# A change to a kernel

A Trainium2 kernel in raw Bass. Each change is traced through the code before it is run; then its result is given, and at the end why.

## The inputs

From the reference program:

~~~python
kernel_name = 'mk_perceiver_d2_seqx_r8_e2c65c'
~~~

The reference program's inputs, by name, type and shape:

~~~text
x: float32 [4, 128, 128]
ctx_1024: float32 [4, 2048, 128]
L0_xattn_Wq: float32 [128, 128]
L0_xattn_bq: float32 [128]
L0_xattn_Wk: float32 [128, 128]
L0_xattn_bk: float32 [128]
L0_xattn_Wv: float32 [128, 128]
L0_xattn_bv: float32 [128]
L0_xattn_Wo: float32 [128, 128]
L0_xattn_bo: float32 [128]
L0_attn_W_in: float32 [128, 512]
L0_attn_conv_w: float32 [256, 1, 4]
L0_attn_conv_b: float32 [256]
L0_attn_W_x: float32 [256, 40]
L0_attn_W_dt: float32 [8, 256]
L0_attn_b_dt: float32 [256]
L0_attn_A_log: float32 [256, 16]
L0_attn_D: float32 [256]
L0_attn_W_out: float32 [256, 128]
L0_ffn_w_gate: float32 [512, 128]
L0_ffn_w_up: float32 [512, 128]
L0_ffn_w_down: float32 [128, 512]
L1_xattn_Wg: float32 [128, 128]
L1_xattn_bg: float32 [128]
L1_xattn_Wo: float32 [128, 128]
L1_xattn_bo: float32 [128]
L1_attn_w_qkv: float32 [384, 128]
L1_attn_w_proj: float32 [128, 128]
L1_attn_b_proj: float32 [128]
L1_attn_rel_bias_table: float32 [32, 16]
L1_ffn_W1: float32 [512, 128]
L1_ffn_b1: float32 [512]
L1_ffn_W2: float32 [128, 512]
L1_ffn_b2: float32 [128]
~~~

## The kernel

This version passes the check below. Parts that the changes do not touch are left out, as marked.

~~~python
from contextlib import ExitStack
import concourse.bass as bass
from concourse import mybir
ALU = mybir.AluOpType
ACT = mybir.ActivationFunctionType
F32 = mybir.dt.float32
BF16 = mybir.dt.bfloat16
AX = mybir.AxisListType.X
P = 128
NB = 4
D = 128
T = NB * P
NH, HD = 16, 8
HG = 4
NG = NH // HG
# ... lines 16 to 18 left out
NS = 16
DTR = 8
# ... lines 21 to 24 left out
NBUCKET = 32
# ... lines 26 to 29 left out
INV255 = 1.0 / 255.0
INV127 = 1.0 / 127.0
BC = 2 * NS
DBC = 3 * BC + DTR
EARLY = [("x", T), ("ident", P), ("wqT", D), ("wkT", D), ("wvT", D)]
COLS = [("bq", 1), ("bk", 1), ("bv", 1), ("head_mask", HG), ("conv_b", DH), ("b_dt", DH), ("d_skip", DH),
        ("a_log", DH * NS), ("b1", IC), ("bg", 1), ("one_hot", BC), ("woT", D), ("head_rows", D)]
LATE = [("w_in", 4 * P), ("w_x", DH * DBC), ("w_dt", DH * P), ("w_out", DH * D), ("w_gateT", INNER),
# ... lines 38 to 44 stand in the diff
def due(ph, t, stage):
    at = t - STAGES[ph][stage]
# ... lines 47 to 53 stand in the diff
def places(fields):
    at, out = 0, {}
    for name, width in fields:
        out[name] = (at, at + width)
        at += width
    return out, at
def two_layers(nc, early, cols, late, rows, ctx_T, taps, ctx, out):
    st = ExitStack()
    with st:
        def sb(name, shape, dt=F32):
            return st.enter_context(nc.sbuf_tensor(name, shape, dt))
# ... lines 65 to 77 left out
        def L(name):
            return late_sb[:, la[name][0]:la[name][1]]
        def row(name):
            return rows_sb[:, ROWS.index(name), :]
        ident = E("ident")
        ctx_T_sb = sb("ctx_T_sb", [P, NB, NC, P])
        ctx_sb = sb("ctx_sb", [P, NB, NC, D])
        bias_vec = sb("bias_vec", [NH, 2 * P])
        REL = 2 * P - 1
        bias_dram = nc.dram_tensor("bias_scratch", (NH, P * (REL + 2)), F32)
# ... lines 88 to 93 left out
        rstd = sb("rstd", [P, NB])
# ... lines 95 to 100 left out
        one_hot_b = sb("one_hot_b", [P, BC], BF16)
# ... lines 102 to 104 left out
        neg_max = sb("neg_max", [P, 4, HG])
        probs = sb("probs", [P, 4, HG, P])
# ... lines 107 to 111 left out
        def turn(branch, shape, dt=F32, at=None):
# ... lines 113 to 116 left out
            at = used.get(branch, 0) if at is None else at
# ... lines 118 to 125 left out
            return flat.rearrange(f"p ({' '.join(names)}) -> p {' '.join(names)}", **dict(zip(names, shape)))
        decay = turn("ssm", [NDA, T])
        wz = turn("heads", [2, HG, NG, HG, HD], at=used["ssm"])
        u = turn("ssm", [DH, T])
        gate = turn("ssm", [DH, T])
        bc_parts = sb("bc_parts", [3 * BC, T], BF16)
# ... lines 132 to 140 left out
        dt_low = turn("ssm", [T])
# ... lines 142 to 149 left out
        w_red = sb("w_red", [P, 5])
# ... lines 151 to 153 left out
        q_heads = turn("heads", [HG, T], at=8960)
        probs_T = turn("heads", [2 * NG, HG, P])
# ... lines 156 to 185 left out
        sums = sb("sums", [P, NB])
# ... lines 187 to 191 left out
        rel_bias = turn("gated", [NH, P])
# ... lines 193 to 204 left out
        bank = [st.enter_context(nc.psum_tensor(f"bank{i}", [P, 512], F32)) for i in range(8)]
# ... lines 206 to 222 left out
        def copied(w):
            name = "turned_act" if by_act(w) else "turned_dve"
            return S[name], copies(w + 1)[name]
        def turned_xn(n, b):
            at = bank[[4 if b % 2 else 7, 6, 5 + b % 2, 7 if b == 3 else b][n]]
            return at[:, 3 * P:4 * P] if n == 1 else at[:, b * P:b * P + P]
        def turned_xq(b):
# ... lines 230 to 236 stand in the diff
            hid hq hqT hqT_sb down g_ps g_sb g_scores c_gate_ps c_gate row_max shift p2 p2T p2T_sb mix mix_sb
            fin ext ext_ps ext_row rng z_inv z_out xnT_all xq8 hid_ps hid_sb h_round h_clip h_q h_q_last down8""".split()
        S = {n: sem("s_" + n) for n in names}
        ctx_T_in = [sem(f"s_ctx_T_in{b}") for b in range(NB)]
        ctx_T_rest_in = sem("s_ctx_T_rest_in")
        ctx_in = [sem(f"s_ctx_in{b}") for b in range(NB)]
        def done(ins, name):
            return ins.then_inc(S[name], 1)
        block = st.enter_context(nc.Block())
        @block.sync
        def _(sp_):
# ... lines 248 to 259 left out
            sp_.wait_ge(S["bias_sb"], 1)
            sp_.wait_ge(S["state"], 2)
            skewed = bass.AP(bias_dram, 0, [[P * (REL + 2), NH], [REL + 2, P], [1, REL]])
            sp_.dma_start(skewed, bias_vec[:, None, 0:REL].to_broadcast([NH, P, REL])).then_inc(S["bias_out"], 16)
            sp_.wait_ge(S["bias_out"], 16)
            sp_.wait_ge(S["x_ready"], 3 * NB)
            by_query = bass.AP(bias_dram, P - 1, [[REL + 1, P], [P * (REL + 2), NH], [1, P]])
# ... lines 267 to 272 left out
        def _(pool):
# ... lines 274 to 279 left out
            link(pool.memset(wz[:, :, :, :, :, :].rearrange("p i j g k d -> p (i j g k d)"), 0.0))
# ... lines 281 to 284 left out
            for i, name in enumerate(("wkT", "wvT")):
                for j in range(HG):
                    done(pool.tensor_copy(wz[:, i, j, :, j, :],
                                          E(name).rearrange("p (g k d) -> p g k d", g=NG, k=HG)[:, :, j, :]), "wz")
            def add_bias(i, name):
# ... lines 290 to 294 left out
                done(pool.tensor_tensor(xb[:, :, :], X[i], row(name)[:, None, :].to_broadcast([P, NB, D]), ALU.add),
                     "xb_ready")
# ... lines 297 to 302 left out
            for j in range(CONV):
                done(pool.tensor_tensor(w_tap[:, j, :], L("w_in")[:, 0:DH * P], w_tap[:, j, :], ALU.mult), "w_tap")
            pool.wait_ge(S["w_scaled"], 1)
            def quantise_weight(i):
# ... lines 307 to 309 left out
                link(pool.tensor_scalar(w_tmp[:, :], L(w_names[i]), w_inv[:, i:i + 1], ROUND, ALU.mult, ALU.add))
                link(pool.tensor_scalar(w_tmp[:, :], w_tmp[:, :], ROUND + top_q, ROUND - top_q, ALU.min, ALU.max))
                done(pool.tensor_scalar(wq[i][:, :], w_tmp[:, :], -ROUND, 1.0, ALU.add, ALU.mult), "w_quant")
# ... lines 313 to 316 left out
            done(pool.tensor_tensor(delta[:, 1, :], du[:, 1, :], sp[:, 1, 1, :], ALU.add), "delta_rest")
            pool.wait_ge(S["delta_rest"], 1)
            pool.wait_ge(S["u"], DH * len(SSM_GROUPS))
# ... lines 320 to 331 left out
            for t in range(4 * NB):
                w = 4 * NB + t
                pool.wait_ge(S["neg_max"], w + 1)
                pool.wait_ge(S["probs_T_ps"], w - 3)
                done(pool.tensor_tensor(probs[:, w % 4], neg_max[:, w % 4, :, None].to_broadcast([P, HG, P]),
# ... lines 337 to 339 left out
        def _(act):
# ... lines 341 to 345 left out
            def rsqrt_var(i, b):
                act.wait_ge(S["ln_mv"], NB * i + b + 1)
                link(act.activation(lnv[:, b:b + 1], mv[:, b, 1:2], ACT.Ln, bias=eps_col[:, :]))
                done(act.activation(rstd[:, b:b + 1], lnv[:, b:b + 1], ACT.Exp, scale=-0.5), "ln_rstd")
            def copy_xn_T(n, b):
# ... lines 351 to 354 left out
                done(act.activation(dst, turned_xn(n, b), ACT.Copy), "xnT_sb")
            def keys(v):
                act.wait_ge(S["kv_ps"], 2 * v + 2 if v else 1)
                done(act.activation(k_T[:, v * P:v * P + P], bank[6][:, 0:P], ACT.Identity, bias=C("bk")), "k_sb")
            def values(v):
                act.wait_ge(S["kv_ps"], 2 * v + 2)
                if v:
                    act.wait_ge(S["v_tok_ps"], v)
                done(act.activation(v_T[:, :], bank[6][:, P:2 * P], ACT.Identity, bias=C("bv")), "vT_sb")
            def channel_inputs(i):
                b0, b1, conv_at, _ = SSM_GROUPS[i]
                n = (b1 - b0) * P
                for hf in range(DH):
                    shared = conv_at[0][0] == conv_at[1][0]
                    act.wait_ge(S["conv_ps"], DH * i + (DH if shared else hf + 1))
                    at, col = conv_at[hf]
                    done(act.activation(u[:, hf, b0 * P:b1 * P], bank[at][:, col:col + n], ACT.Silu,
                                        bias=C("conv_b", hf)), "u")
            def gates(i):
                b0, b1, _, (gate_bank, at) = SSM_GROUPS[i]
                n = (b1 - b0) * P
                act.wait_ge(S["gates_ps"], i + 1)
                done(act.activation(gate[:, :, b0 * P:b1 * P],
                                    bank[gate_bank][:, at:at + DH * n].rearrange("p (h t) -> p h t", h=DH),
                                    ACT.Silu), "gate_sb")
            def self_keys(b0, b1):
                act.wait_ge(S["kv_ps"], 2 * NB + (1 if b1 < NB else 2))
                src = bank[6 if b1 < NB else 5][:, b0 * P:b1 * P]
                done(act.activation(k_T[:, b0 * P:b1 * P], src, ACT.Copy), "k_sb")
            def copy_probs(w):
                act.wait_ge(S["probs_T_ps"], w + 1)
                if w // NG >= 2:
                    act.wait_ge(S["sums_ps"], w // NG - 1)
                done(act.activation(probs_T[:, w % (2 * NG)].rearrange("p h k -> p (h k)"), turned_bank(w)[:, :],
                                    ACT.Copy), "turned_act")
            def exponentials(w):
                own = probs[:, w % 4].rearrange("p h k -> p (h k)")
                if w >= 4 * NB:
                    act.wait_ge(S["less_pool"], w - 4 * NB + 1)
                    done(act.activation(own, own, ACT.Exp), "probs")
                elif w % NG >= LESS_BY_DVE:
                    act.wait_ge(S["less_dve"], (NG - LESS_BY_DVE) * (w // NG) + w % NG - LESS_BY_DVE + 1)
                    done(act.activation(own, own, ACT.Exp), "probs")
                else:
                    act.wait_ge(S["neg_max"], w + 1)
                    if w >= 4:
                        act.wait_ge(S["probs_T_ps"], w - 3)
                    for j in range(HG):
                        ins = act.activation(probs[:, w % 4, j, :], bank[w % NG][:, j * P:j * P + P], ACT.Exp,
                                             bias=neg_max[:, w % 4, j:j + 1])
                    done(ins, "probs")
            def sum_weights(i):
# ... lines 407 to 409 left out
                done(act.activation(w_tmp[:, :], L(w_names[i]), ACT.Abs, accum_out=w_red[:, i:i + 1]), "w_red_act")
            def inverse(v):
# ... lines 412 to 415 left out
                done(act.activation(inv_T[:, :], inv_T[:, :], ACT.Exp, scale=-1.0), "inv_sum")
            def first_attention():
                for t in range(STEPS[0]):
# ... lines 419 to 434 left out
                    if due(0, t, "inverse") is not None:
                        inverse(due(0, t, "inverse"))
                    if due(0, t, "rstd") is not None:
                        rsqrt_var(1, due(0, t, "rstd"))
                        if due(0, t, "rstd") == NB - 1:
                            act.preload_act_table_set("silu_and_others")
                    if due(0, t, "turn") is not None:
                        copy_xn_T(1, due(0, t, "turn"))
            def second_attention():
                for t in range(STEPS[1]):
                    w = 4 * NB + t
                    exponentials(w)
                    if due(1, t, "inverse") is not None:
                        inverse(NB + due(1, t, "inverse"))
                    if t >= 1 and by_act(w - 1):
                        copy_probs(w - 1)
                    if due(1, t, "rstd") is not None:
                        rsqrt_var(5, due(1, t, "rstd"))
                    if t == 4:
                        self_keys(NB - 1, NB)
            def constants():
                done(act.activation(one_hot_b[:, :], C("one_hot", 0, BC), ACT.Copy), "consts")
                done(act.activation(ident_b[:, :], ident, ACT.Copy), "consts")
                done(act.activation(ident_255[:, :], ident[0:2 * IC, 0:2 * IC], ACT.Copy, scale=INV255), "consts")
            def rates():
                a_rates = a_neg[:, :, :].rearrange("p a n -> p (a n)")
                link(act.activation(a_rates, C("a_log", 0, DH * NS), ACT.Exp))
                done(act.activation(a_rates, a_rates, ACT.Copy, scale=-1.0), "a_neg")
# ... lines 463 to 468 left out
            rsqrt_var(0, 2)
            copy_xn_T(0, 1)
            rsqrt_var(0, 3)
            act.wait_ge(S["cols_in"], 16)
            keys(0)
            copy_xn_T(0, 2)
            copy_xn_T(0, 3)
# ... lines 476 to 490 stand in the diff
                done(act.activation(sp[:, hf, 0, :], bank[4 + hf][:, :], ACT.Abs, bias=C("b_dt", hf)), "sp_abs")
            for hf in range(DH):
                act.wait_ge(S["sp_abs"], hf + 1)
                link(act.activation(sp[:, hf, 2, :], sp[:, hf, 0, :], ACT.Exp, scale=-1.0))
                done(act.activation(sp[:, hf, 1, :], sp[:, hf, 2, :], ACT.Ln, bias=1.0), "sp_exp")
            def copy_c(n):
                act.wait_ge(S["c_ps"], n + 1)
                if n >= 2:
                    act.wait_ge(S["read"], DH * (n - 1))
                done(act.activation(c_sb[:, n % 2, :], bank[2][:, :], ACT.Copy), "c_sb")
            def copy_du_T(hf):
                act.wait_ge(S["duT"], hf + 1)
                done(act.activation(du_T[:, :, hf, :], bank[1][:, :].rearrange("p (b c) -> p b c", b=NB), ACT.Copy),
                     "duT_sb")
            def scale_du(n):
# ... lines 506 to 511 left out
                for b in range(NB):
                    ins = act.activation(du_B[:, b].rearrange("p h c -> p (h c)"), du_T[:, b].rearrange("p h c -> p (h c)"),
                                         ACT.Copy, scale=b_tok[:, b, n:n + 1])
                done(ins, "du_B")
            act.wait_ge(S["a_neg"], 1)
            for k in range(NS * DH):
# ... lines 518 to 526 left out
                done(act.activation(dst, src, ACT.Exp, scale=a_neg[:, hf, n:n + 1]), "decay")
                if k == 0:
                    copy_c(0)
                    act.wait_ge(S["b_tok_ps"], 1)
                    done(act.activation(b_tok[:, :, :].rearrange("p b n -> p (b n)"), bank[5][:, 0:NB * NS], ACT.Copy),
# ... lines 532 to 539 left out
            for b in range(NB):
                act.wait_ge(S["q_mul"], b // 2 + 1)
                done(act.activation(q_rnd[:, b, :], xn[:, b, :], ACT.Identity, scale=q_mul[:, b:b + 1],
                                    bias=round_col[:, :]), "q_rnd")
            def copy_xq_T(b):
                act.wait_ge(S["xqT"], b + 1)
                done(act.activation(xq_T[:, b * P:b * P + P], turned_xq(b), ACT.Copy), "xqT_sb")
            def silu(b):
                act.wait_ge(S["q_gate"], 1)
                act.wait_ge(S["gate_ps"], b + 1)
                done(act.activation(sw[:, b, :], bank[1 + b % 2][:, :], ACT.Silu, scale=q_gate[:, b:b + 1]), "silu")
            def round_hidden(b):
                act.wait_ge(S["h_mul"], b // 2 + 1)
                done(act.activation(h_rnd[:, b, :], hid[:, b, :], ACT.Identity, scale=h_mul[:, b:b + 1],
                                    bias=round_col[:, :]), "h_rnd")
            def copy_hq_T(b):
                act.wait_ge(S["hqT"], b + 1)
                done(act.activation(hq_T[:, b].rearrange("p c t -> p (c t)"),
                                    bank[5 + b % 2][:, 0:256].bitcast(BF16), ACT.Copy), "hqT_sb")
# ... lines 559 to 575 left out
            def copy_g(b):
                act.wait_ge(S["g_ps"], b + 1)
                done(act.activation(g_T[:, b * P:b * P + P], bank[4 + b % 2][:, b * P:b * P + P], ACT.Copy),
# ... lines 579 to 591 left out
            def copy_mix(b):
# ... lines 593 to 595 left out
                done(act.activation(mix_T[:, b % 2, :], bank[6][:, (b % 2) * P:(b % 2) * P + P], ACT.Copy), "mix_sb")
# ... lines 597 to 616 left out
            inverse(2 * NB - 1)
            rsqrt_var(5, 3)
            act.preload_act_table_set("gelu_and_others")
            for b in (2, 3):
                act.wait_ge(S["xn"], 5 * NB + b + 1)
                done(act.activation(X[5][:, b, :], late_proj(b), ACT.Copy), "x_ready")
            act.wait_ge(S["z_out"], 1)
            for c in range(IC):
                act.wait_ge(S["hid_ps"], c + 1)
                done(act.activation(h_T[:, c, :], bank[c][:, :], ACT.Gelu, scale=zs[:, 0, 5:6],
                                    bias=C("b1", c)), "hid_sb")
            act.wait_ge(S["z_inv"], 2)
            for c in range(IC - 1):
                done(act.activation(h_r1[:, c, :], h_T[:, c, :], ACT.Identity, scale=zs[:, 1, 1:2], bias=round_col[:, :]),
# ... lines 631 to 637 left out
        def _(dve):
# ... lines 639 to 654 left out
            def normed(i, b):
                dve.wait_ge(S["ln_rstd"], NB * i + b + 1)
                done(dve.tensor_scalar(xn[:, b, :], X[i][:, b, :], mv[:, b, 0:1], rstd[:, b:b + 1],
                                       ALU.subtract, ALU.mult), "xn")
            def place_values(b, src):
                own = bass.AP(v_heads, b * HG * NG * HG * HD,
                              [[NB * HG * NG * HG * HD, P], [(NG * HG + 1) * HD, HG], [HG * HD, NG], [1, HD]])
                return dve.tensor_copy(own, src.rearrange("p (g j d) -> p j g d", g=NG, j=HG))
            def keys_values(v):
                dve.wait_ge(S["v_tok_ps"], v + 1)
                done(place_values(v, bank[6][:, 2 * P:3 * P]), "v_sb")
            def reduce_weight(i):
                dve.wait_ge(S["late_in"], 16)
# ... lines 668 to 675 stand in the diff
            def weight_inverses():
                dve.wait_ge(S["w_all"], 1)
                link(dve.tensor_scalar(w_scale[:, 3:5], bank[0][:, 8:10], INV127, 1e-8, ALU.mult, ALU.max))
                done(dve.reciprocal(w_inv[:, :], w_scale[:, :]), "w_scaled")
            def queries(ph, b):
                dve.wait_ge(S["q_ps"], (2 if b else 1) if ph == 0 else 3 + b // (NB - 1))
                dve.wait_ge(S["cols_in"], 16)
                cols = slice(b * P, b * P + P)
# ... lines 684 to 686 left out
                if ph == 0:
                    ins = dve.scalar_tensor_tensor(q_heads[:, :, cols], q, C("bq"), mask, ALU.add, ALU.mult)
                else:
                    ins = dve.tensor_tensor(q_heads[:, :, cols], q, mask, ALU.mult)
                done(ins, "q_heads")
            def copy_probs(w):
                dve.wait_ge(S["probs_T_ps"], w + 1)
# ... lines 694 to 697 left out
            def scaled(v):
                dve.wait_ge(S["inv_sum"], v + 1)
                if v >= 2:
                    dve.wait_ge(S["proj"], v - 1)
                done(dve.tensor_tensor(attn_T[:, v % 2, :], heads_bank(v)[:, 0:P], inv_T[:, :], ALU.mult), "attn")
            def maxima(w):
                dve.wait_ge(S["scores"], w // NG + 1)
                if w >= 4:
                    dve.wait_ge(S["probs"], w - 3)
                done(dve.tensor_reduce(neg_max[:, w % 4, :], bank[w % NG][:, :].rearrange("p (h k) -> p h k", h=HG),
                                       AX, ALU.max, negate=True), "neg_max")
            def less_maxima(w):
                dve.wait_ge(S["neg_max"], w + 1)
                if w >= 4:
                    dve.wait_ge(S["probs_T_ps"], w - 3)
                done(dve.tensor_tensor(probs[:, w % 4], bank[w % NG][:, :].rearrange("p (h k) -> p h k", h=HG),
                                       neg_max[:, w % 4, :, None].to_broadcast([P, HG, P]), ALU.add), "less_dve")
            def biased_maxima(w):
                t, g = w % (4 * NB), w % NG
                dve.wait_ge(S["scores"], w // NG + 1)
# ... lines 718 to 720 left out
                for j in range(HG):
                    ins = dve.tensor_tensor_reduce(neg_biased[:, t % 4, j, :], bank[g][:, j * P:j * P + P],
                                                   rel_bias[:, HG * g + j, :], -1.0, HIGHEST,
                                                   ALU.add, ALU.min, neg_max[:, w % 4, j:j + 1])
                done(ins, "neg_max")
# ... lines 726 to 729 left out
            def project_add(i_out, ph, b):
                v = ph * NB + b
                dve.wait_ge(S["proj"], v + 1)
                dve.wait_ge(S["xb_ready"], 1 if ph == 0 else 3)
                done(dve.tensor_tensor(X[i_out][:, b, :], heads_bank(v)[:, 2 * P:3 * P], xb[:, b, :], ALU.add), "x_ready")
                moments(i_out, b)
            def first_attention():
                for t in range(STEPS[0]):
                    b, g = t // NG, t % NG
                    if g == 0 and b < NB:
                        for i in range(NG):
# ... lines 741 to 746 stand in the diff
                        keys_values(0)
                    if t == 3 or g == 2 and 0 < b < NB - 1:
                        keys_values(b + 1)
                    if g in (1, 3) and b < NB:
# ... lines 751 to 760 stand in the diff
                        normed(1, due(0, t, "norm"))
                    if t in (11, 15):
                        reduce_weight(3 if t == 11 else 4)
                    if t == 18:
                        weight_inverses()
            def second_attention():
                for t in range(STEPS[1]):
# ... lines 768 to 771 left out
                    if t in (2, 3):
                        dve.wait_ge(S["v_ps"], 1)
                        for i in range(2):
                            i += 2 * (t - 2)
                            done(place_values(i, bank[7][:, i * P:i * P + P]), "v_sb")
                    if t in (3, 5):
                        queries(1, (3, 5).index(t) + 2)
                    if due(1, t, "scale") is not None:
                        scaled(NB + due(1, t, "scale"))
                    if due(1, t, "add") is not None:
                        project_add(5, 1, due(1, t, "add"))
                    if due(1, t, "norm") is not None:
                        normed(5, due(1, t, "norm"))
                        token_extremes(due(1, t, "norm"))
# ... lines 786 to 791 left out
            def affine_step(i):
                z = zs[:, i, :]
                link(dve.tensor_scalar(z[:, 0:1], rng[:, i, 0:1], rng[:, i, 1:2], 1e-8, ALU.add, ALU.max))
                done(dve.reciprocal(z[:, 1:2], z[:, 0:1]), "z_inv")
                dve.wait_ge(S["z_inv"], i + 1)
            def affine_bounds(i, w):
# ... lines 798 to 801 left out
                link(dve.tensor_scalar(z[:, 2:3], z[:, 7:8], ROUND, ROUND, ALU.add, ALU.max))
                link(dve.tensor_scalar(z[:, 6:7], z[:, 2:3], ROUND + 255.0, -1.0, ALU.min, ALU.mult))
                mark(dve.tensor_scalar(z[:, 3:4], z[:, 6:7], 2.0 * ROUND, None, ALU.add))
                link(dve.tensor_scalar(z[:, 4:5], z[:, 6:7], 2.0 * ROUND, 255.0, ALU.add, ALU.add))
# ... lines 806 to 808 left out
            dve.wait_ge(S["early_in"], 16)
            moments(0, 0)
            moments(0, 1)
            normed(0, 0)
            moments(0, 2)
            normed(0, 1)
            moments(0, 3)
            queries(0, 0)
# ... lines 817 to 822 stand in the diff
                done(dve.tensor_copy(bc_parts[0:end, :], bc_rest[0:end, :]), "bc_parts")
                dve.wait_ge(S["bc_parts"], 1 if end > BC else 2)
            for hf in range(DH):
                dve.wait_ge(S["sp_abs"], hf + 1)
                ins = dve.tensor_scalar(du[:, hf, :], bank[4 + hf][:, :], C("b_dt", hf), 0.0, ALU.add, ALU.max)
            done(ins, "dt_base")
            dve.wait_ge(S["dt_base"], 1)
            dve.wait_ge(S["sp_exp"], 1)
            done(dve.tensor_tensor(delta[:, 0, :], du[:, 0, :], sp[:, 0, 1, :], ALU.add), "delta")
            dve.wait_ge(S["delta"], 1)
            dve.wait_ge(S["u"], DH * (len(SSM_GROUPS) - 1) + 1)
# ... lines 834 to 844 left out
            for k in range(NS * DH):
# ... lines 846 to 858 left out
                done(dve.tensor_tensor_scan(state[:, k % 3, :], decay[:, k % NDA, :], bank[3 + k % 3][:, :], 0.0,
                                            ALU.mult, ALU.add), "state")
# ... lines 861 to 866 left out
            dve.wait_ge(S["gate_sb"], len(SSM_GROUPS))
# ... lines 868 to 870 left out
            for b in range(NB):
                dve.wait_ge(S["out_ps"], b + 1)
                done(dve.tensor_tensor(X[2][:, b, :], bank[b][:, 0:P], X[1][:, b, :], ALU.add), "x_ready")
# ... lines 874 to 900 left out
            for b in range(NB):
                dve.wait_ge(S["q_rnd"], b + 1)
                done(dve.tensor_scalar(xq[:, b, :], q_rnd[:, b, :], -ROUND, None, ALU.add), "xq")
# ... lines 904 to 908 left out
            def rounded(b):
                dve.wait_ge(S["h_rnd"], b + 1)
                done(dve.tensor_scalar(hq[:, b, :], h_rnd[:, b, :], -ROUND, None, ALU.add), "hq")
# ... lines 912 to 921 left out
            for b in range(NB):
                dve.wait_ge(S["down"], b + 1)
                done(dve.scalar_tensor_tensor(X[3][:, b, :], bank[7 if b % 2 else 0][:, 0:D], h_out[:, b:b + 1],
                                              X[2][:, b, :], ALU.mult, ALU.add), "x_ready")
# ... lines 926 to 932 left out
            def shifts(b):
                dve.wait_ge(S["row_max"], 4 * b + 4)
                link(dve.tensor_reduce(top[:, b:b + 1], row_max[:, b, :], AX, ALU.max))
                link(dve.tensor_tensor(top_c[:, b:b + 1], top[:, b:b + 1], c_gate[:, b:b + 1], ALU.add))
                done(dve.tensor_tensor(shift[:, b:b + 1], c_gate[:, b:b + 1], top_c[:, b:b + 1], ALU.subtract), "shift")
            def finish_gated(b):
                dve.wait_ge(S["p2"], 4 * b + 4)
                link(dve.tensor_reduce(sums[:, b:b + 1], part_sum[:, b, :], AX, ALU.add))
                link(dve.reciprocal(inv[:, b:b + 1], sums[:, b:b + 1]))
                dve.wait_ge(S["fin"], b + 1)
                dve.wait_ge(S["xb_ready"], 2)
                done(dve.scalar_tensor_tensor(X[4][:, b, :], bank[7][:, 128 + (b % 2) * P:256 + (b % 2) * P],
                                              inv[:, b:b + 1], xb[:, b, :], ALU.mult, ALU.add), "x_ready")
# ... lines 946 to 977 left out
            def late_normed(b):
                dve.wait_ge(S["ln_rstd"], 5 * NB + b + 1)
                done(dve.tensor_scalar(xn[:, b, :], late_proj(b), mv[:, b, 0:1], rstd[:, b:b + 1],
# ... lines 981 to 985 left out
            scaled(2 * NB - 1)
# ... lines 987 to 992 left out
            rounded_at = mark(dve.tensor_scalar(t1, bank[6][:, :], zs[:, 0, 1:2], ROUND, ALU.mult, ALU.add))
# ... lines 994 to 996 left out
            done(dve.tensor_scalar(xq_T[:, :], t2, -ROUND, None, ALU.add), "xq8")
# ... lines 998 to 1005 left out
            rounded_at = mark(dve.tensor_scalar(h_r1[:, last, :], h_T[:, last, :], zs[:, 1, 1:2], ROUND,
                                                ALU.mult, ALU.add))
# ... lines 1008 to 1015 left out
            def quantised(c):
                done(dve.tensor_scalar(h_q[:, c, :], h_r2[:, c, :], -ROUND, None, ALU.add), "h_q")
# ... lines 1018 to 1024 left out
            dve.wait_ge(S["xb_ready"], 4)
            dve.wait_ge(S["z_out"], 2)
            for b in range(NB):
                dve.wait_ge(S["down8"], b + 1)
                done(dve.scalar_tensor_tensor(X[6][:, b, :], bank[3 + b][:, 0:D], zs[:, 1, 5:6], xb[:, b, :],
                                              ALU.mult, ALU.add), "x_ready")
        @block.tensor
        def _(pe):
            def mm(dst, lhsT, rhs, start=True, stop=True):
                return pe.matmul(dst, lhsT, rhs, start=start, stop=stop)
            def turn_xn(i, n, b):
                pe.wait_ge(S["xn"], NB * i + b + 1)
                if n == 3:
                    pe.wait_ge(S["p2"] if b < 3 else S["x_ready"], 4 * NB)
                elif n == 1:
                    pe.wait_ge(S["v_sb"], NB)
                    if b:
                        pe.wait_ge(S["xnT_sb"], NB * n + b)
                elif b >= 2:
                    pe.wait_ge(S["xnT_sb"], NB * n + b - 1)
                if n == 0 and b == 0:
                    pe.wait_ge(S["wz"], HG)
                done(pe.transpose(turned_xn(n, b), xn[:, b, :], ident), "xnT")
            def keep_warm(n, at):
                for _ in range(n):
                    mm(bank[at][:, 0:2 * P], ones[:, :].bitcast(BF16)[:, 0:P], ones[:, :].bitcast(BF16))
            def keys_values(v, i):
                if i == 0 and v:
                    pe.wait_ge(S["v_sb"], v)
                elif v == 0 and i == 1:
                    pe.wait_ge(S["k_sb"], 1)
                for j in range(HG):
                    if v == i == 0 and j == HG // 2:
                        keep_warm(FILLS["ctx_rest"], 7)
                    pe.wait_ge(ctx_T_rest_in if v == 0 and j >= HG // 2 else ctx_T_in[v], 16)
                    for g in range(NG):
                        ins = mm(bank[6][32 * g:32 * g + 32, i * P:i * P + P],
                                 wz[:, i, j, g].rearrange("p k d -> p (k d)"),
                                 ctx_T_sb[:, v, NG * j + g, :], j == 0, j == HG - 1)
                done(ins, "kv_ps")
            def turn_values(v):
                pe.wait_ge(S["k_sb"], v + 1)
                pe.wait_ge(S["vT_sb"], v + 1)
                done(pe.transpose(bank[6][:, 2 * P:3 * P], v_T[:, :], ident), "v_tok_ps")
            def weight_sums():
                pe.wait_ge(S["late_in"], 16)
                pe.wait_ge(S["ones_set"], 1)
# ... lines 1072 to 1079 stand in the diff
            def channels(i, part):
                b0, b1, conv_at, (gate_bank, at) = SSM_GROUPS[i]
                n = (b1 - b0) * P
                pe.wait_ge(S["xnT_sb"], NB + b1)
                if part == "gates":
                    pe.wait_ge(S["w_scaled"], 1)
                    for hf in range(DH):
                        ins = mm(bank[gate_bank][:, at + hf * n:at + hf * n + n],
                                 L("w_in")[:, (DH + hf) * P:(DH + hf + 1) * P], xn_pad[:, b0:b1, CONV - 1:])
                    done(ins, "gates_ps")
                    return
                pe.wait_ge(S["w_tap"], CONV)
                conv_bank, col = conv_at[part]
                for j in range(CONV):
                    ins = mm(bank[conv_bank][:, col:col + n], w_tap[:, j, part * P:part * P + P],
                             xn_pad[:, b0:b1, j:j + P], j == 0, j == CONV - 1)
                done(ins, "conv_ps")
            def self_queries_keys(b0, b1):
                cols = slice(b0 * P, b1 * P)
                pe.wait_ge(S["xnT_sb"], 3 * NB + b1)
                q_at, k_at = bank[5][:, cols], bank[6][:, cols]
                if b0:
                    pe.wait_ge(S["v_sb"], 2 * NB)
                    pe.wait_ge(S["q_heads"], 2 * NB - 1)
                    q_at, k_at = bank[7][:, 0:P], bank[5][:, cols]
                done(mm(q_at, L("wqkvT")[:, 0:D], xn_T[:, cols]), "q_ps")
                done(mm(k_at, L("wqkvT")[:, D:2 * D], xn_T[:, cols]), "kv_ps")
            def self_values():
                pe.wait_ge(S["xnT_sb"], 4 * NB)
                for b in range(NB):
                    ins = mm(bank[7][:, b * P:b * P + P], xn_T[:, b * P:b * P + P], L("wqkvT")[:, 2 * D:3 * D])
                done(ins, "v_ps")
            def turn_probs(w, fills=0):
                if w % (4 * NB) >= 2:
                    pe.wait_ge(*copied(w - 2))
                elif w == 4 * NB + 1:
                    pe.wait_ge(S["k_sb"], NB + 2)
                for _ in range(fills):
                    mm(turned_bank(w)[:, 0:2 * P], ones[:, :].bitcast(BF16)[:, 0:P], ones[:, :].bitcast(BF16))
                pe.wait_ge(S["probs"], w + 1)
                for j in range(HG):
                    ins = pe.transpose(turned_bank(w)[:, j * P:j * P + P], probs[:, w % 4, j, :], ident)
                done(ins, "probs_T_ps")
            def by_heads(v, col, left):
                for j in range(HG):
                    for g in range(NG):
                        ins = mm(heads_bank(v)[32 * g:32 * g + 32, col:col + P], left(j, g),
                                 probs_T[:, (4 * v + g) % (2 * NG), j, :], j == 0, j == HG - 1)
                return ins
            def heads(ph, b):
# ... lines 1130 to 1132 left out
                pe.wait_ge(S["v_sb"], v + 1)
                if ph == 0:
                    pe.wait_ge(S["q_heads"], NB)
                    if b:
                        pe.wait_ge(S["x_ready"], b)
                elif b == 0:
                    pe.wait_ge(S["k_sb"], NB + 3)
                elif b == 1:
                    pe.wait_ge(S["q_heads"], 2 * NB)
# ... lines 1142 to 1147 left out
            def scores(ph, b):
                cols = slice(b * P, b * P + P)
                pe.wait_ge(S["k_sb"], b + 1 if ph == 0 else NB + (1, 2, 2, 3)[b])
                pe.wait_ge(S["q_heads"], ph * NB + b + 1)
                if b and ph == 0:
                    pe.wait_ge(S["probs"], NG * (b - 1) + LESS_BY_DVE)
                    pe.wait_ge(S["less_dve"], (NG - LESS_BY_DVE) * b)
                elif b:
                    pe.wait_ge(S["neg_max"], 4 * NB + NG * b)
                for j in range(HG):
                    for g in range(NG):
                        rows = slice(32 * g, 32 * g + 32)
                        ins = mm(bank[g][:, j * P:j * P + P], q_heads[rows, j, cols], k_T[rows, cols])
                done(ins, "scores")
            def project(v, w_o):
                pe.wait_ge(S["attn"], v + 1)
                done(mm(heads_bank(v)[:, 2 * P:3 * P], attn_T[:, v % 2, :], w_o), "proj")
            def first_attention():
                for t in range(STEPS[0]):
# ... lines 1167 to 1169 left out
                    if g == 0 and b < NB:
                        scores(0, b)
                    if t == 0:
                        turn_xn(0, 0, 2)
                        turn_xn(0, 0, 3)
                        pe.wait_ge(S["xnT_sb"], NB)
                        done(mm(bank[5][:, P:T], E("wqT"), xn_T[:, P:T]), "q_ps")
                        pe.wait_ge(S["wz"], 2 * HG)
# ... lines 1178 to 1202 stand in the diff
                        scores(1, t // NG)
                    if t == 0:
                        turn_xn(4, 3, NB - 1)
                        self_values()
                    if t >= 2:
                        turn_probs(4 * NB + t - 2, FILLS["first_exp"] if t == 2 else 0)
                    if due(1, t, "heads") is not None:
                        heads(1, due(1, t, "heads"))
                    if due(1, t, "sums") is not None:
                        head_sums(1, due(1, t, "sums"))
                    if due(1, t, "project") is not None:
                        project(NB + due(1, t, "project"), L("w_projT"))
# ... lines 1215 to 1217 left out
            keep_warm(FILLS["early_in"], 7)
            pe.wait_ge(S["early_in"], 16)
            pe.wait_ge(S["wz"], HG)
            turn_xn(0, 0, 0)
            turn_xn(0, 0, 1)
            pe.wait_ge(S["xnT_sb"], 1)
            done(mm(bank[5][:, 0:P], E("wqT"), xn_T[:, 0:P]), "q_ps")
# ... lines 1225 to 1239 stand in the diff
            keep_warm(FILLS["bc_parts"], 7)
            pe.wait_ge(S["bc_parts"], 2)
            pe.wait_ge(S["consts"], 2)
            def spread_b(n):
                if n == 2:
                    pe.wait_ge(S["drive"], DH + 1)
                elif n > 2:
                    pe.wait_ge(S["drive"], drives_before(DH * n))
                else:
                    pe.wait_ge(S["gate_sb"], len(SSM_GROUPS))
                if n not in BY_PE:
                    done(mm(bank[spread_bank(n)][:, :], one_hot_b[0:3 * BC, n:n + 1].to_broadcast([3 * BC, P]),
                            bc_parts[:, :]), "b_ps")
            def spread_c(n):
                if n >= 1:
                    pe.wait_ge(S["c_sb"], n)
                done(mm(bank[2][:, :], one_hot_b[0:3 * BC, NS + n:NS + n + 1].to_broadcast([3 * BC, P]),
                        bc_parts[:, :]), "c_ps")
            def tokens_of_b():
                pe.wait_ge(S["dt_base"], 1)
                for b in range(NB):
                    for hf in range(DH):
                        ins = mm(bank[5][:, b * NS:b * NS + NS], u[:, hf, b * P:b * P + P],
                                 L("w_x")[:, hf * DBC:hf * DBC + NS], hf == 0, hf == DH - 1)
                done(ins, "b_tok_ps")
            def turn_du(hf):
# ... lines 1266 to 1269 left out
                for b in range(NB):
                    ins = pe.transpose(bank[1][:, b * P:b * P + P], du[:, hf, b * P:b * P + P], ident)
                done(ins, "duT")
            def drive(k):
# ... lines 1274 to 1276 left out
                for b in range(NB):
                    ins = pe.transpose(bank[3 + k % 3][:, b * P:b * P + P], du_B[:, b, hf, :], ident)
# ... lines 1279 to 1285 left out
            for hf in range(DH):
                mm(bank[6 + hf][:, :], skip[:, hf, :], u[:, hf, :], True, False)
            for k in range(NS * DH):
# ... lines 1289 to 1303 left out
                done(mm(bank[6 + hf][:, :], ident, read[:, k % 3, :], False, n == NS - 1), "y")
            for hf in range(DH):
                pe.wait_ge(S["y2"], hf + 1)
                for b in range(NB):
                    ins = mm(bank[b][:, 0:P], y2[:, hf, b * P:b * P + P],
                             L("w_out")[:, hf * D:hf * D + D], hf == 0, hf == DH - 1)
# ... lines 1310 to 1316 left out
            def gate_up(b):
# ... lines 1318 to 1321 left out
                done(mm(bank[1 + b % 2][:, :], xq_T[:, b * P:b * P + P], wq[0][:, :]), "gate_ps")
                if b >= 2:
                    pe.wait_ge(S["hid"], b - 1)
                done(mm(bank[3 + b % 2][:, :], xq_T[:, b * P:b * P + P], wq[1][:, :]), "up_ps")
# ... lines 1326 to 1333 left out
            def down(b):
# ... lines 1335 to 1338 left out
                for c in range(IC):
                    ins = mm(bank[7 if b % 2 else 0][:, 0:D], hq_T[:, b, c, :], wq[2][:, c * P:c * P + P],
# ... lines 1341 to 1350 left out
            keep_warm(FILLS["hidden"], 0)
# ... lines 1352 to 1355 left out
            keep_warm(FILLS["hidden_rest"], 1)
# ... lines 1357 to 1360 left out
            keep_warm(FILLS["swiglu_out"], 1)
            def gated_queries(b):
# ... lines 1363 to 1365 left out
                done(mm(bank[4 + b % 2][:, b * P:b * P + P], L("wgT"), xn_T[:, b * P:b * P + P]), "g_ps")
            def gated_scores(b, g):
                if b >= 1:
                    pe.wait_ge(S["p2"], 4 * (b - 1) + g + 1)
                done(mm(bank[g][:, :], g_T[:, b * P:b * P + P],
                        ctx_T_sb[:, b, 4 * g:4 * g + 4, :].rearrange("p c k -> p (c k)")), "g_scores")
            def mix(b, g):
# ... lines 1373 to 1377 left out
                for c in range(4):
                    ins = mm(bank[6][:, (b % 2) * P:(b % 2) * P + P], ctx_sb[:, b, HG * c + g, :], p2_T[:, w % 4, c, :],
                             g == 0 and c == 0, g == 3 and c == 3)
                done(ins, "mix")
            def project_mix(b):
# ... lines 1383 to 1387 left out
                done(mm(bank[7][:, 128 + (b % 2) * P:256 + (b % 2) * P], mix_T[:, b % 2, :], L("wo1")), "fin")
            turn_xn(3, 2, 0)
# ... lines 1390 to 1392 left out
            for g in range(4):
                gated_scores(0, g)
                if g == 1:
                    for b in range(1, NB):
                        turn_xn(3, 2, b)
            pe.wait_ge(S["xnT_sb"], 3 * NB)
            for b in range(NB):
                ins = mm(bank[7][:, b:b + 1], xn_T[:, b * P:b * P + P], C("bg"))
# ... lines 1401 to 1404 left out
            for b in range(NB):
                for g in range(4):
# ... lines 1407 to 1410 left out
                    for c in range(4):
                        ins = pe.transpose(bank[4 + w % 2][:, c * P:c * P + P], p2[:, b % 2, g, c * P:c * P + P], ident)
# ... lines 1413 to 1421 left out
            for b in range(NB - 1):
                turn_xn(4, 3, b)
# ... lines 1424 to 1426 left out
            def late_project(b):
                v = NB + b
                pe.wait_ge(S["xb_ready"], 3)
                pe.wait_ge(S["neg_max"], 8 * NB)
                mm(late_proj(b), ident, xb[:, b, :], True, False)
                pe.wait_ge(S["attn"], v + 1)
                done(mm(late_proj(b), attn_T[:, v % 2, :], L("w_projT"), False, True), "proj")
            def turn_last_xn(b):
                pe.wait_ge(S["xn"], 5 * NB + b + 1)
                ins = pe.transpose(bank[6][:, b * P:b * P + P], xn[:, b, :], ident)
                if b == NB - 1:
                    done(ins, "xnT_all")
            def extremes(i):
                pe.wait_ge(S["ext"], NB + i)
                done(pe.transpose(bank[7][0:2 * IC, 384:512], ext[:, i, :, :].rearrange("p m c -> p (m c)"), ident),
# ... lines 1442 to 1538 left out
~~~

## The check

Each version is built for the chip and then run in the instruction-level simulator with its race detector on. The run must end, and the outputs must be finite and agree with the reference within bounds. A version can fail by a data race, a semaphore race, a deadlock, NaN or inf, wrong values, a read of memory that it has not written, or a refusal by the build. The simulator fills memory that was never written with NaN and refuses most reads of bytes that still belong to an earlier tile. The race detector takes semaphore waits and drains, with what follows from them, as order. Queue order serves between TensorE's matmuls and transposes, except in the row-tile case below; on another engine it does not order a compute instruction's write after an earlier compute instruction's read, whatever the distance. It also counts as data races, when nothing orders them, two engines on one PSUM bank and 32-partition quadrant, reads included; two matmuls from different row tiles of one tiling mode into one bank and quadrant; and two Pool instructions in which different Q7 cores both read or both write the same 16 partitions, the cores being counted from each operand's start partition. A wait on an engine's compute instruction covers its earlier compute instructions. Most reads of SBUF or PSUM bytes last written under another tensor's name are refused, padding included.

## Change 1, to the kernel above

~~~diff
--- before.py
+++ after.py
@@ -38,7 +38,7 @@
         ("w_upT", INNER), ("w_downT", INNER), ("w1T", INNER), ("w2T", INNER), ("wgT", D), ("wo1", D),
         ("wqkvT", 3 * D), ("w_projT", D), ("bias_table", NH), ("bias_hot", 2 * P)]
 ROWS = ["bo0", "bo1", "b_proj", "b2"]
-STAGES = (dict(heads=6, sums=7, inverse=7, scale=7, project=8, add=9, rstd=10, norm=10, turn=12),
+STAGES = (dict(heads=6, sums=7, inverse=7, scale=7, project=8, add=8, rstd=10, norm=10, turn=12),
           dict(heads=5, sums=5, inverse=5, scale=7, project=8, add=8, rstd=9, norm=11))
 COPIED_BY_ACT = (0, 2), (0, 1, 2)
 LESS_BY_DVE = 2
@@ -47,7 +47,7 @@
     return at // NG if at % NG == 0 and 0 <= at // NG < NB else None
 STEPS = NG * (NB - 1) + STAGES[0]["turn"] + 1, 4 * NB
 BY_PE = tuple(range(5, NS, 2))
-CHANNELS = {19: [(0, 0)], 20: [(0, 1)], 21: [(0, "gates"), (1, "gates"), (1, 0), (1, 1)]}
+CHANNELS = {19: [(0, 0)], 20: [(0, 1)], 21: [(1, 0), (1, 1)]}
 FILLS = {"early_in": 22, "ctx_rest": 8, "first_scores": 3, "first_exp": 18, "bc_parts": 16, "hidden": 12, "hidden_rest": 12, "swiglu_out": 4}
 SSM_GROUPS = [(0, 2, [(1, 0), (1, 2 * P)], (0, 0)), (2, 3, [(2, 0), (2, P)], (2, 2 * P)),
               (3, 4, [(3, 0), (5, 0)], (4, 0))]
@@ -230,7 +230,7 @@
             return bank[0 if b % 2 else 7][:, 0:P // 2].bitcast(BF16)
         names = """taps_in early_in cols_in late_in rows_in bias_out bias_in stored consts ones_set eps_set act_step dve_step
             pool_step w_red w_diag w_all w_scaled w_quant bias_vec bias_sb ln_mv ln_rstd xn xnT xnT_sb x_ready
-            xb_ready q_ps q_heads wz kv_ps k_sb vT_sb v_tok_ps v_ps v_sb scores neg_max probs probs_T_ps
+            xb_ready q_ps q_heads wz kv_ps k_sb vT_sb v_tok_ps v_ps v_sb scores neg_max w_sums probs probs_T_ps
             turned_act turned_dve less_dve less_pool sum_ones sums_ps inv_sum attn proj gates_ps conv_ps w_tap u gate_sb dbc_ps
             bc_hi bc_parts dt_sb dt_ps sp_abs sp_exp dt_base delta delta_rest du du_rest read_last skip a_neg pads w_red_act b_ps c_ps c_sb
             decay drive drive_pe b_tok_ps b_tok duT duT_sb du_B state read y y2 out_ps q_mul q_rnd h_mul h_rnd xq q_gate xqT xqT_sb gate_ps up_ps silu
@@ -476,15 +476,15 @@
             first_attention()
             channel_inputs(0)
             channel_inputs(1)
+            channel_inputs(2)
             gates(0)
             gates(1)
-            channel_inputs(2)
+            act.wait_ge(S["dbc_ps"], 1)
+            done(act.activation(dt_low[96:96 + DTR, :], bank[6][96:96 + DTR, :], ACT.Copy), "dt_sb")
+            done(act.activation(bc_parts[:, :], bank[6][0:3 * BC, :], ACT.Copy), "bc_hi")
             gates(2)
             for hf in range(DH):
                 done(act.activation(skip[:, hf, :], ident, ACT.Copy, scale=C("d_skip", hf)), "skip")
-            act.wait_ge(S["dbc_ps"], 1)
-            done(act.activation(dt_low[96:96 + DTR, :], bank[6][96:96 + DTR, :], ACT.Copy), "dt_sb")
-            done(act.activation(bc_parts[:, :], bank[6][0:3 * BC, :], ACT.Copy), "bc_hi")
             act.preload_act_table_set("natural_log_exp_and_others")
             for hf in range(DH):
                 act.wait_ge(S["dt_ps"], hf + 1)
@@ -668,8 +668,7 @@
                 done(dve.tensor_reduce(w_red[:, i:i + 1], L(w_names[i]), AX, ALU.add if i < 3 else ALU.max,
                                        apply_absolute_value=True), "w_red")
             def weight_sums():
-                dve.wait_ge(S["bias_vec"], 1)
-                done(dve.tensor_copy(bias_vec[:, :], bank[0][0:NH, 2 * P:4 * P]), "bias_sb")
+                dve.wait_ge(S["w_sums"], 1)
                 link(dve.tensor_reduce(w_pair[:, :], bank[0][0:2, P:2 * P], AX, ALU.max))
                 link(dve.tensor_scalar(w_scale[:, 0:3], bank[0][:, 0:3], 1.0 / (INNER * D), 1e-5, ALU.mult, ALU.max))
                 done(dve.tensor_scalar(w_diag[:, :], ident[0:2, 0:2], w_pair[:, 0:1], None, ALU.mult), "w_diag")
@@ -741,6 +740,10 @@
                             maxima(t + i)
                         for i in range(LESS_BY_DVE, NG):
                             less_maxima(t + i)
+                    if due(0, t, "scale") is not None:
+                        scaled(due(0, t, "scale"))
+                    if due(0, t, "add") is not None:
+                        project_add(1, 0, due(0, t, "add"))
                     if t == 1:
                         queries(0, 1)
                         dve.wait_ge(S["pads"], 1)
@@ -751,10 +754,6 @@
                         copy_probs(t)
                     if t in (2, 5):
                         queries(0, (2, 5).index(t) + 2)
-                    if due(0, t, "scale") is not None:
-                        scaled(due(0, t, "scale"))
-                    if due(0, t, "add") is not None:
-                        project_add(1, 0, due(0, t, "add"))
                     if t == 17:
                         weight_sums()
                     if due(0, t, "norm") is not None:
@@ -817,6 +816,8 @@
             normed(0, 2)
             normed(0, 3)
             first_attention()
+            dve.wait_ge(S["bias_vec"], 1)
+            done(dve.tensor_copy(bias_vec[:, :], bank[1][0:NH, 0:2 * P]), "bias_sb")
             dve.wait_ge(S["bc_hi"], 1)
             for rest, end in ((bank[6], 2 * BC), (bc_rest, BC)):
                 link(dve.tensor_tensor(bc_rest[0:end, :], rest[0:end, :], bc_parts[0:end, :], ALU.subtract))
@@ -1072,8 +1073,9 @@
                 pe.wait_ge(S["w_red"], 2)
                 pe.wait_ge(S["w_red_act"], 3)
                 mm(bank[0][:, 0:3], ones[:, :], w_red[:, 0:3])
-                pe.transpose(bank[0][0:2, P:2 * P], w_red[:, 3:5], ident)
-                done(mm(bank[0][0:NH, 2 * P:4 * P], L("bias_table")[0:NBUCKET, :], L("bias_hot")[0:NBUCKET, :]), "bias_vec")
+                done(pe.transpose(bank[0][0:2, P:2 * P], w_red[:, 3:5], ident), "w_sums")
+            def bias_by_distance():
+                done(mm(bank[1][0:NH, 0:2 * P], L("bias_table")[0:NBUCKET, :], L("bias_hot")[0:NBUCKET, :]), "bias_vec")
             def spread_maxima():
                 pe.wait_ge(S["w_diag"], 1)
                 done(mm(bank[0][:, 8:10], ones[0:2, :], w_diag[:, :]), "w_all")
@@ -1178,25 +1180,25 @@
                         keys_values(0, 1)
                     if t == 1:
                         turn_values(0)
+                    if t == 17:
+                        weight_sums()
+                    if due(0, t, "turn") is not None:
+                        turn_xn(1, 1, due(0, t, "turn"))
                     if due(0, t, "project") is not None:
                         project(due(0, t, "project"), C("woT", 0, D))
                     if t == 2 or g == 0 and 0 < b < NB - 1:
                         keys_values(b + 1, 0)
                         keys_values(b + 1, 1)
-                    if t == 17:
-                        weight_sums()
                     if due(0, t, "heads") is not None:
                         heads(0, due(0, t, "heads"))
                     if due(0, t, "sums") is not None:
                         head_sums(0, due(0, t, "sums"))
+                    if t == 19:
+                        spread_maxima()
                     if t == 3 or g == 2 and 0 < b < NB - 1:
                         turn_values(b + 1)
-                    if due(0, t, "turn") is not None:
-                        turn_xn(1, 1, due(0, t, "turn"))
                     for group, part in CHANNELS.get(t, ()):
                         channels(group, part)
-                    if t == 18:
-                        spread_maxima()
             def second_attention():
                 for t in range(STEPS[1]):
                     if t % NG == 0:
@@ -1225,15 +1227,23 @@
             keys_values(0, 0)
             keep_warm(FILLS["first_scores"], 7)
             first_attention()
-            for part in (0, 1, "gates"):
-                channels(2, part)
-            for i, (b0, b1, _, _) in enumerate(SSM_GROUPS):
+            channels(2, 0)
+            channels(2, 1)
+            def small_projections(i):
+                b0, b1, _, _ = SSM_GROUPS[i]
                 cols = slice(b0 * P, b1 * P)
                 for hf in range(DH):
                     pe.wait_ge(S["u"], DH * i + hf + 1)
                     ins = mm(bank[6][0:DBC, cols], L("w_x")[:, hf * DBC:(hf + 1) * DBC], u[:, hf, cols],
                              hf == 0, hf == DH - 1)
-            done(ins, "dbc_ps")
+                return ins
+            small_projections(0)
+            small_projections(1)
+            channels(0, "gates")
+            channels(1, "gates")
+            done(small_projections(2), "dbc_ps")
+            channels(2, "gates")
+            bias_by_distance()
             pe.wait_ge(S["dt_sb"], 1)
             for hf in range(DH):
                 done(mm(bank[4 + hf][:, :], L("w_dt")[96:96 + DTR, hf * P:hf * P + P], dt_low[96:96 + DTR, :]), "dt_ps")
~~~

### Trace

1. Hunks in order.
- STAGES[0] `add` goes from 9 to 8.
- CHANNELS loses its "gates" entries at t=21.
- Semaphore name `w_sums` is added.
- ACT order: `channel_inputs(2)` comes before `gates(0)` and `gates(1)`. The `dt_sb` and `bc_hi` copies (bank 6) now come before `gates(2)` (bank 4).
- DVE `weight_sums` waits `w_sums` and no longer copies `bias_vec`.
- DVE `scaled`/`project_add` move up, ahead of queries and `copy_probs`.
- The DVE bias copy now follows `first_attention` and reads `bank[1][0:NH, 0:2P]`.
- PE `weight_sums` ends at the transpose with `w_sums`. The bias matmul becomes `bias_by_distance`, into bank 1.
- PE `turn_xn` moves up, and `spread_maxima` moves from t=18 to t=19.
- PE tail: `small_projections(0)`, `(1)`, gates 0 and 1, `small_projections(2)` with `dbc_ps`, gates 2, bias, then the `dt_sb` wait.

2. Stage times in phase 0 (NG=4). Heads fall at 6, 10, 14, 18; sums, inverse and scale at 7, 11, 15, 19; project and add at 8, 12, 16, 20; norm at 10, 14, 18, 22; turn at 12, 16, 20, 24. STEPS[0] is 25.

3. Can DVE and PE block each other now that add shares a step with project? At t=8 DVE issues maxima 8 to 11 and less_maxima 10 and 11, then `project_add(0)` waits proj 1. PE at t=8 does `scores(0, 2)`, which needs q_heads 3 (DVE t=2), probs 6 and less_dve 4 (DVE t=4). `project(0)` then waits attn 1, from `scaled(0)` at DVE t=7. All of that lies behind DVE's t=8 block. The PE lines 1167 to 1169 are left out.

4. Is `scaled(0)` ahead of `copy_probs(7)` at t=7 a cycle? It waits inv_sum 1, which comes from ACT's `inverse(0)`, fed by PE's `head_sums(0)` at t=7. The PE step there concerns probabilities copied earlier: `turn_probs(7)` would need `copied(5)`, done by DVE at t=5. No printed wait reaches `copy_probs(7)`.

5. `turn_xn(1, 1, 0)` now precedes `project` at t=12. It waits xn 5 (DVE norm at t=10) and v_sb 4 (DVE `keys_values(3)` at t=10). At t=16 it waits xnT_sb 5, from ACT t=12. Each source lies behind. Bank 6 columns 3P to 4P are free of other engines' reads, since `v_sb` at NB follows every key/value read.

6. `spread_maxima` at t=19: DVE at t=18 sits in `weight_inverses` on w_all 1. Before it, PE must pass `heads(0, 3)` at 18, with x_ready 3 from DVE t=16, and `head_sums(0, 3)` at 19, whose body is not printed. The copy for w=15 is DVE t=15. In first attention, `scaled(3)` at DVE t=19 is needed only by `project(3)` at t=20. No cycle is visible.

7. Bank 0 sums: the DVE wait on `w_sums` covers the earlier ones-matmul on PE. `spread_maxima` waits w_diag 1, the last of three DVE instructions, so both bank 0 reads are over. Gates 0 into bank 0 waits w_scaled 1, which follows the read of columns 8:10.

8. Gates 1 write bank 2 columns 256:512, beside group 1's conv at 0:256. Could ACT still be reading the conv? `small_projections(1)` waits `u` 3 and 4 just ahead on PE. Both reads of bank 2 are complete by then.

9. Bias in bank 1: the conv of group 0 is read by `channel_inputs(0)`, and PE waited u 2. The output is 256 columns on 16 partitions. DVE waits bias_vec 1 and reads those same bytes, and `bias_vec` reaches 1 once. SP still waits `bias_sb`. `dt_base`, later on DVE, covers the read before later bank 1 work that depends on du.

10. The accumulation in bank 6 runs one column group at a time, each start then stop. The gates between go to other banks, so finished columns keep their data. ACT's chain is u 5 and 6 from `channel_inputs(2)`, gates 0 and 1 after gates_ps 2, then dbc_ps. PE supplies these in matching order, so there is no deadlock.

11. Bank 4 at the end. `SSM_GROUPS[2]` has gate place `(4, 0)`, so `channels(2, "gates")` writes bank 4 columns 0:256 and brings gates_ps to 3. ACT's `gates(2)` waits gates_ps 3 and reads `bank[4][:, 0:256]`. PE next issues the bias matmul, then `pe.wait_ge(S["dt_sb"], 1)`, then `mm(bank[4 + hf][:, :], ...)`. With hf=0 that writes all of bank 4. What keeps this write behind ACT's read?

12. In the old order `gates(2)` came before the `dt_low` copy, so `dt_sb` at 1 covered the read, a wait on an engine's compute instruction covering its earlier compute instructions. Now the `dt_low` copy precedes `gates(2)`, with the `bc_hi` copy in between. `dt_sb` at 1 therefore says nothing about `gates(2)`. The other PE waits before the dt matmul are u 6 and w_scaled 1, plus those inside `channels`; none concerns gate_sb 3. The first printed wait on `gate_sb` is in `spread_b`, after the dt matmuls.

13. The overlap is concrete: all 128 partitions, columns 0:256 of bank 4, PE write against ACT read. `dt_sb` can be raised while PE is still in gates 2. ACT must still copy 512 columns for `bc_hi` before `gates(2)` reads, so PE's overwrite may well land first and put dt values into the gate. The Trainium skill's page on PSUM also says a TensorE write and a ScalarE access on one bank and quadrant must be kept apart. Bank 5 is safe: its conv is read in `channel_inputs(2)`, before `dt_sb`.

14. Weighing. The handshakes in first attention close on printed lines, apart from a few left-out bodies. The unordered pair on bank 4 exists on every schedule, because the only wait between the two accesses fires before the read. Wrong gate values could follow, but the detector would meet the conflict first. The forecast is a data race between `gates(2)` on ACT and the first dt matmul on PE.

Verdict before the run: it fails with a data race (chance of passing: 3 in 100).

### Result

The version failed with a data race.

~~~text
PsumBankConflict: PSUM bank conflict (core 0): PE WRITE(bank4) and the earlier Activation READ(bank4) both use PSUM bank 4, partitions 0-31, and nothing orders them: the earlier instruction is Activation instruction #107 and engine PE is only synchronized with Activation instructions through #105.
Prior Instruction I-536 : ACT Activation wait:S[s_gates_ps]>=3 out=[dt.float32@region_set+3456:[[15104, 128], [512, 2], [1, 128]]] in=[dt.float32@bank4_set:[[512, 128], [1, 256]], 0, 1, 0] func=ActivationFunctionType.Silu  update:S[s_gate_sb]++1
Current Instruction I-2606 :  PE Matmult wait:S[s_dt_sb]>=1 out=[dt.float32@bank4_set:[[512, 128], [1, 512]]] in=[dt.float32@region_set+1461760:[[15104, 8], [1, 512]], dt.float32@late_sb_set+464592:[[4832, 8], [1, 128]]] start_tensor_calc=True stop_tensor_calc=True tile_size=(32, 128) tile_position=(96, 0)  update:S[s_dt_ps]++1
~~~

## Trying a fix

Steps 11 to 13 found this: I-536 is `gates(2)` reading bank 4, I-2606 the first dt matmul. Its `dt_sb` wait orders PE only through Activation #105; the read is #107. PE needs `gate_sb` at 3 there, which keeps ACT's new order.

~~~diff
--- before.py
+++ after.py
@@ -1246,4 +1246,5 @@
             bias_by_distance()
             pe.wait_ge(S["dt_sb"], 1)
+            pe.wait_ge(S["gate_sb"], len(SSM_GROUPS))
             for hf in range(DH):
                 done(mm(bank[4 + hf][:, :], L("w_dt")[96:96 + DTR, hf * P:hf * P + P], dt_low[96:96 + DTR, :]), "dt_ps")
~~~

`gate_sb` rises once per `gates(i)`, so 3 means the bank 4 read is over. `gates(2)` waits only `gates_ps` 3, issued by PE before the new wait, and everything ahead of it on ACT is fed earlier too, so no cycle arises. Bank 5 is covered by `u` 6, and bank 1 by DVE's later increments. The risk left is a second fault hidden behind this one, in left-out lines or the reordered attention steps. Chance of passing: 86 in 100.

The patched version passed the check.

The pass confirms that `gate_sb` at 3 orders the bank 4 write behind ACT's read and that no deadlock follows; the patched version was not run on a chip. It cures the fault. What it gives up is the overlap of the dt matmul into bank 5 with the `bc_hi` copy and `gates(2)`: that matmul needed no such wait and is held as well. With the last group's gates in bank 4, the matmul into that bank has to come after `gates(2)` in any case. Putting `gates(2)` back ahead of the `dt_low` copy on ACT would also order the pair, but would take back that part of the change (not run).

## Why change 1 failed

The rule that decides the case comes from the stated check: a wait on an engine's compute instruction covers that instruction and its earlier compute instructions, never a later one. In the earlier kernel `gates(2)` stood before the `dt_low` copy on ACT, so the `dt_sb` wait protected bank 4 without naming it.

A chip could be harmed: the Trainium skill's page on PSUM says that a TensorE write and a ScalarE read on one bank and quadrant at the same time raise an error, and that the read mostly returns wrong data. An early overwrite would also feed dt values to the gate (not run).

The trace in hindsight. The forecast was right. Step 12 decided it: `dt_sb` at 1 "says nothing about `gates(2)`". Steps 11 and 12 hold. Steps 3, 4 and 6 closed the stage handshakes partly over left-out lines of the PE and ACT loops and the `head_sums` body. Step 13's "PE's overwrite may well land first" is a timing guess that no run shows. The patched version keeps the moved stages, `small_projections` and `bias_by_distance`, so its pass settles for the checker the doubts in steps 3 to 10. It does not test bank 5 in step 13 under `dt_sb` alone, since the added wait now stands ahead of that matmul too.

To carry over. When an instruction whose semaphore another engine waits on is moved ahead of another access on its own engine, list the banks and buffers that the waiting engine touches next and check that some wait still covers that access wherever the two conflict. When the cure is a wait for the access itself, check that nothing ahead of the access needs what the waiting engine does afterwards, and count the overlap that is lost.
